# A change to a kernel

A Trainium2 kernel in raw Bass. Each change is traced through the code before it is run; then its result is given, and at the end why.

## The inputs

From the reference program:

~~~python
kernel_name = 'mk_xattn_ffn_d1_seqx_r8_02c0a2'
~~~

The reference program's inputs, by name, type and shape:

~~~text
x: float32 [4, 256, 128]
ctx_512: float32 [4, 64, 64]
L0_xattn_Wk: float32 [128, 128]
L0_xattn_bk: float32 [128]
L0_xattn_Wq: float32 [128, 128]
L0_xattn_bq: float32 [128]
L0_xattn_Wv: float32 [128, 128]
L0_xattn_bv: float32 [128]
L0_xattn_Wck: float32 [64, 128]
L0_xattn_bck: float32 [128]
L0_xattn_Wcq: float32 [128, 128]
L0_xattn_bcq: float32 [128]
L0_xattn_Wcv: float32 [64, 128]
L0_xattn_bcv: float32 [128]
L0_xattn_Wp: float32 [128, 128]
L0_xattn_bp: float32 [128]
L0_ffn_Wr: float32 [128, 32]
L0_ffn_br: float32 [32]
L0_ffn_Wg_s: float32 [128, 64]
L0_ffn_bg_s: float32 [64]
L0_ffn_Wu_s: float32 [128, 64]
L0_ffn_bu_s: float32 [64]
L0_ffn_Wd_s: float32 [64, 128]
L0_ffn_bd_s: float32 [128]
L0_ffn_Wg: float32 [32, 128, 64]
L0_ffn_bg: float32 [32, 64]
L0_ffn_Wu: float32 [32, 128, 64]
L0_ffn_bu: float32 [32, 64]
L0_ffn_Wd: float32 [32, 64, 128]
L0_ffn_bd: float32 [32, 128]
~~~

## The kernel

This version passes the check below. Parts that the changes do not touch are left out, as marked.

~~~python
from contextlib import ExitStack
import concourse.bass as bass
from concourse import mybir
F32 = mybir.dt.float32
F32R = mybir.dt.float32r
BF16 = mybir.dt.bfloat16
ACT = mybir.ActivationFunctionType
ALU = mybir.AluOpType
AX = mybir.AxisListType
P = 128
BATCH, SEQ, C = 4, 256, 128
CTX, CTX_C = 64, 64
HEADS, D = 16, 8
GROUP = 4
GROUPS = HEADS // GROUP
STEPS = BATCH * GROUPS
TOKENS = BATCH * SEQ
CTX_KEYS = BATCH * CTX
TILES = TOKENS // P
CHUNK = 512
CHUNKS = TOKENS // CHUNK
PARTS = 3
QUERY_PARTS, KEY_PARTS = (0, 1, 0), (0, 0, 1)
NORM_GROUPS = ((0, 2), (2, 4), (4, 8))
SHIFT_ROW = PARTS * GROUP * D
ROWS = SHIFT_ROW + GROUP
PART = GROUP * D
RING = 4
EXPERTS, TOP, INNER = 32, 8, 64
SPREADS = 4
SPREAD_UNITS = 4
PAIRS = EXPERTS // 2
UNITS = PAIRS + 1
SHARED = PAIRS
SCALE = float(1.0 / D ** 0.5)
LN_EPS = 1e-5
MASKED = -1e30
TINY = 1.37e-30
BIAS_GATE, BIAS_UP = 0, UNITS
BIAS_Q, BIAS_K, BIAS_CQ, BIAS_CK = range(2 * UNITS, 2 * UNITS + 4)
BIAS_ROWS = 2 * UNITS + 4
ORDER = ((1, BIAS_K), (0, BIAS_Q), (2, BIAS_CQ))
LEAD = 12
LAST = 4
WORK = ([(u, c) for c in range(CHUNKS) for u in range(LEAD)]
        + [(u, c) for u in range(LEAD, UNITS - LAST) for c in range(CHUNKS)]
        + [(u, c) for c in range(CHUNKS) for u in range(UNITS - LAST, UNITS)])
ITEMS = len(WORK)
assert WORK[-1][0] == SHARED
SLOTS = 6
ROUND_STEP = STEPS - SLOTS
FIRST_USE = {u: min(n for n, e in enumerate(WORK) if e[0] == u) for u in range(UNITS)}
ROUND_AT = {n: u for n, u in zip((2, 3, 4, 5, 6, 7, 14, 16, 18, 20, 22), range(SLOTS, UNITS))}
CHUNK_DONE = [max(n for n, e in enumerate(WORK) if e[1] == c) for c in range(CHUNKS)]
assert all(n < FIRST_USE[u] for n, u in ROUND_AT.items()) and len(ROUND_AT) == UNITS - SLOTS
B_NAT0, B_NATC, B_NAT1, B_ST, B_OUT, B_MISC = 0, 1, 2, 4, 6, 7
B_MAX = B_NAT1 + 1
B_GATE, B_UP, B_WIDE = 0, 2, 4
B_QKC, B_VALUE, B_BIAS, B_CK = 4, 7, 2, 3
B_CV = B_OUT
FIRST_BATCHES = 2
def build(nc, x, ctx, w, out):
    with ExitStack() as stack:
        def sb(name, shape, dt=F32, until=None):
            return (until or stack).enter_context(nc.sbuf_tensor(name, shape, dt))
        def sem(name):
            return stack.enter_context(nc.semaphore(name))
        psum = stack.enter_context(nc.psum_tensor("psum", [P, 8, CHUNK], F32))
# ... lines 69 to 121 left out
        top = sb("top", [P, 2, TOP])
# ... lines 123 to 179 left out
        selected = sem("selected")
# ... lines 181 to 184 left out
        v_chain = sem("v_chain")
# ... lines 186 to 203 left out
        max_done = sem("max_done")
        normalized = sem("normalized")
        yT_split = sem("yT_split")
        x1_ready = sem("x1_ready")
# ... lines 208 to 254 left out
        t_out = sem("t_out")
# ... lines 256 to 258 left out
        m_router = sem("m_router")
        t_route = sem("t_route")
        m_gate = sem("m_gate")
        m_up = sem("m_up")
        m_wide = sem("m_wide")
        m_down = sem("m_down")
        t_ffn = sem("t_ffn")
        x_t = x.rearrange("a s c -> (a s) c").rearrange("(t p) c -> p t c", p=P)
        out_t = out.rearrange("a s c -> (a s) c").rearrange("(t p) c -> p t c", p=P)
        def row(v):
            return v.rearrange("(o n) -> o n", o=1)
        def bank(n, cols=CHUNK):
            return psum[:, n, 0:cols]
        def tokens(b, tile=None):
            lo = b * SEQ + (tile or 0) * P
            return slice(lo, lo + (SEQ if tile is None else P))
        TAIL = ("y_turn", "project", "x2_turn", "router")
        tail_at = {0: [("x_pair", FIRST_BATCHES)]}
        for b in range(FIRST_BATCHES, BATCH):
            tail_at[2 * b - 3] = [("keys_queries", b)]
            tail_at[2 * b - 2] = [("cross_values", b)]
        late_at = {}
        between_at = {}
        for b in range(BATCH - 2):
            for n, name in enumerate(TAIL):
                tail_at.setdefault(4 * b + 6 + n, []).append((name, b))
            between_at[4 * b + 8] = [("norm", b)]
        late_at[11] = [("route_turn", 0)]
        late_at[STEPS - 3] = [("y_turn", 2)]
        tail_at[STEPS - 2] = [("project", 2)]
        tail_at[STEPS - 1] = [("route_turn", 1)]
        pe_beside = {(0, "B"): [("attend", STEPS - 1), ("turn_out", STEPS - 2)],
                     (0, "C"): [("x2_turn", 2)],
                     (1, "B"): [("turn_out", STEPS - 1)],
                     (1, "C"): [("router", 2)],
                     (2, "C"): [("y_turn", 3)],
                     (3, "C"): [("project", 3)],
                     (5, "C"): [("route_turn", 2), ("x2_turn", 3)],
                     (6, "C"): [("router", 3)],
                     (LEAD - 2, "B"): [("route_turn", 3)]}
        act_beside = {(0, "B"): [("x2_turn", 2)],
                      (2, "B"): [("router", 2)],
                      (3, "A"): [("y_turn", 3)],
                      (5, "C"): [("route_turn", 2), ("x2_turn", 3)],
                      (7, "B"): [("router", 3)],
                      (LEAD - 2, "B"): [("route_turn", 3)]}
        v_beside = {(0, "C"): [("turn_out", STEPS - 2), ("x2_turn", 2)],
                    (1, "C"): [("turn_out", STEPS - 1), ("router", 2)],
                    (2, "C"): [("top", 2)],
                    (3, "A"): [("y_turn", 3)],
                    (3, "C"): [("project", 3), ("stats", 3)],
                    (4, "A"): [("weights", 2)],
                    (4, "C"): [("norm", 3)],
                    (6, "A"): [("x2_turn", 3)],
                    (6, "C"): [("router", 3)],
                    (7, "C"): [("top", 3)],
                    (8, "C"): [("weights", 3)]}
        RSTD_ITEM = 4
        LAST_ITEM = ITEMS - 1
        POOL_LO = [*range(LEAD), LAST_ITEM - 2]
        VECTOR_LO = [n for n in range(LAST_ITEM) if n not in POOL_LO]
        def projected(b, n, half):
            if n == 0:
                return keys[:, half, tokens(b)]
            return queries[:, half, b, n - 1, :]
        def product_bank(b, n):
            if b < FIRST_BATCHES:
                return bank(B_QKC + n, SEQ)
            half = n % 2
            return psum[:, B_MISC, SEQ * half:SEQ * (half + 1)]
        def value_bank(b):
            half = b >= FIRST_BATCHES
            return psum[:, B_VALUE, SEQ * half:SEQ * (half + 1)]
        def turned_bank(i):
            return {STEPS - 4: B_NAT0, STEPS - 3: B_NATC, STEPS - 2: B_NAT1 + 1, STEPS - 1: B_OUT}.get(i, B_MISC)
        def hi_of(u):
            return w_ffn_hi[:, u, :, :] if u < SLOTS else w_late_hi[:, u - SLOTS, :, :]
        def lo_of(u):
            return w_ffn_lo[:, u, :, :] if u < SLOTS else w_late_lo[:, u - SLOTS, :, :]
        def lo_done(n):
            if n in POOL_LO:
                return pool_lo_done, POOL_LO.index(n) + 1
            return hid_lo_done, VECTOR_LO.index(n) + 1
        def routed(n):
            return sum(u != SHARED for u, _ in WORK[:n])
        def rows_of(n):
            return slice(INNER if WORK[n][0] == SHARED else 0, P)
        HALF = CHUNK // 2
        HALVES = (slice(0, HALF), slice(HALF, CHUNK))
        block = stack.enter_context(nc.Block())
        def rows_of_part(part):
            return slice(part, SHIFT_ROW, PARTS)
        def keys_of(b, g):
            if b == 0 and g:
                return pool_placed_k[g], 48
            return placed_k[b % 2][g], 48 * (b // 2 + (b % 2 == 1 or g == 0))
        def place_keys(eng, b, g, parts=range(PARTS)):
            mine = slice(PART * g, PART * (g + 1))
            for part in parts:
                half = KEY_PARTS[part]
                eng.dma_start(key_rows[rows_of_part(part), b % 2, g, :].bitcast(F32),
                              keys[mine, half, tokens(b)].bitcast(F32)).then_inc(keys_of(b, g)[0], 16)
        def place_queries(eng, b, g, parts=range(PARTS)):
            mine = slice(PART * g, PART * (g + 1))
            for part in parts:
                half = QUERY_PARTS[part]
                eng.dma_start(query_rows[rows_of_part(part), b % 2, g, :, :].bitcast(F32),
                              queries[mine, half, b, :, :].bitcast(F32)).then_inc(placed_q[b % 2][g], 16)
        def place_ctx_keys(eng, g):
            for part, half in enumerate(KEY_PARTS):
                eng.dma_start(ckey_rows[rows_of_part(part), g, :].bitcast(F32),
                              ckeys[PART * g:PART * (g + 1), half, :].bitcast(F32)).then_inc(placed_ck[g], 16)
        def key_block(i, j):
            b, g = divmod(i, GROUPS)
            return (key_blocks[0:ROWS, i % RING, j, :], key_rows[0:ROWS, b % 2, g, :].bitcast(F32),
                    head_mask[0:ROWS, j:j + 1])
        def ckey_block(g, j):
            return (ckey_blocks[0:ROWS, g, :, j, :],
                    ckey_rows[0:ROWS, g, :].rearrange("p (b k) -> p b k", b=BATCH).bitcast(F32),
                    head_mask[0:ROWS, j:j + 1])
# ... lines 379 to 392 left out
        def load_unit(sp, u):
# ... lines 394 to 396 left out
            if u == SHARED:
                sp.dma_start(w_ffn[:, slot, 0, 0:INNER], w["Wg_s"]).then_inc(in_ffn[slot], 16)
                sp.dma_start(w_ffn[:, slot, 0, INNER:P], w["Wu_s"]).then_inc(in_ffn[slot], 16)
                sp.dma_start(w_ffn[INNER:P, slot, 2, :], w["Wd_s"]).then_inc(in_ffn[slot], 16)
                return
            for n, name in enumerate(("Wg", "Wu")):
                sp.dma_start(w_ffn[:, slot, n, :].rearrange("h (e i) -> h e i", e=2),
# ... lines 404 to 408 left out
            def load_x(k):
                lo, hi = NORM_GROUPS[k]
                sp.dma_start(x_sb[:, lo:hi, :], x_t[:, lo:hi, :]).then_inc(in_x[k], 16)
# ... lines 412 to 458 left out
        def _(pool):
            chained = [0]
            def chain(ins):
                chained[0] += 1
                ins.then_inc(g_chain, 1)
                pool.wait_ge(g_chain, chained[0])
# ... lines 465 to 471 left out
            def first_rstd(k):
                lo, hi = NORM_GROUPS[k]
                pool.wait_ge(var_ready, k + 1)
                pool.tensor_tensor(rstd[:, lo:hi], var_eps[:, lo:hi], minus_half[:, 0:hi - lo],
                                   ALU.pow).then_inc(have_rstd, 1)
# ... lines 477 to 502 left out
            def expand_ctx(g):
                pool.wait_ge(placed_ck[g], 48)
                for j in range(GROUP):
                    blocks, rows, mine = ckey_block(g, j)
                    pool.tensor_tensor(blocks, rows, mine.unsqueeze(2).to_broadcast([ROWS, BATCH, CTX]),
                                       ALU.mult).then_inc(pool_ckey_blocks_set, 1)
# ... lines 509 to 513 left out
            def add_bp(b):
                for t in (2 * b, 2 * b + 1):
                    ins = pool.tensor_tensor(x_sb[:, t, :], x_sb[:, t, :], b_wide[:, 2, :], ALU.add)
                ins.then_inc(have_x_bp, 1)
# ... lines 518 to 530 left out
            def split_unit(u):
                pool.wait_ge(ffn_rounded, u + 1)
                pool.tensor_tensor(lo_of(u), w_ffn[:, u % SLOTS, :, :], hi_of(u).bitcast(F32),
                                   ALU.subtract).then_inc(ffn_lo, 1)
            def add_y(i):
                b, g = divmod(i, GROUPS)
                pool.wait_ge(normalized, i + 1)
                if g == 0 and b >= 2:
                    pool.wait_ge(t_y, b - 1)
                pool.tensor_tensor(y_nat[:, b % 2, :, PART * g:PART * (g + 1)],
                                   o_norm[:, i % 2, 0:2 * PART].rearrange("p (t c) -> p t c", t=2),
                                   o_norm[:, i % 2, 2 * PART:4 * PART].rearrange("p (t c) -> p t c", t=2),
                                   ALU.add).then_inc(y_added, 1)
            def tail(name, b):
                if name == "project":
                    pool.wait_ge(var2_ready, b + 1)
                    pool.tensor_tensor(rstd[:, 2 * b:2 * b + 2], var_eps[:, 2 * b:2 * b + 2], minus_half[:, 0:2],
                                       ALU.pow).then_inc(have_rstd, 1)
                    pool.wait_ge(x2_normed, 2 * b + 2)
# ... lines 550 to 591 left out
            def lower_half(n):
                pool.wait_ge(hid_rounded, n + 1)
                if n >= 3:
                    pool.wait_ge(m_down, n - 2)
                pool.tensor_tensor(hid_lo[:, n % 3, :], hid[:, n % 3, :], hid_hi[:, n % 3, :].bitcast(F32),
                                   ALU.subtract).then_inc(pool_lo_done, 1)
# ... lines 598 to 609 left out
        def _(act):
# ... lines 611 to 614 left out
            def expand(i):
                b, g = divmod(i, GROUPS)
                if i == 0:
                    act.wait_ge(have_mask, 1)
                act.wait_ge(*keys_of(b, g))
                if i >= RING:
                    act.wait_ge(m_st, 4 * (i - RING) + 4)
                for j in (2, 3):
                    blocks, rows, mine = key_block(i, j)
                    act.activation(blocks, rows, ACT.Identity, scale=mine).then_inc(a_blocks_set, 1)
            def expand_ctx(g):
                act.wait_ge(placed_ck[g], 48)
                for j in (2, 3):
                    blocks, rows, mine = ckey_block(g, j)
                    act.activation(blocks, rows, ACT.Identity, scale=mine).then_inc(a_ckey_blocks_set, 1)
            def copy_hi(dst, src, done):
                act.copy(dst, src).then_inc(done, 1)
# ... lines 632 to 638 left out
            def round_x(b):
                act.wait_ge(t_x, b + 1)
                copy_hi(xT_hi[:, tokens(b)], bank(b % 2, SEQ), xT_rounded)
            def round_qkc(b, n):
                bias = ORDER[n][1]
                act.wait_ge(m_qkc, 3 * b + max(n, b >= FIRST_BATCHES) + 1)
                act.activation(projected(b, n, 0), product_bank(b, n), ACT.Identity,
                               bias=bias_cols[:, bias:bias + 1]).then_inc(qkc_rounded, 1)
# ... lines 647 to 665 left out
            def shift(i):
                b, g = divmod(i, GROUPS)
                act.wait_ge(t_max, i + 1)
                act.copy(query_rows[SHIFT_ROW:ROWS, b % 2, g, :, :],
                         psum[0:GROUP, B_MAX, :].rearrange("p (s n) -> p s n", s=2)).then_inc(shift_placed, 1)
            def exps(i, parts):
                if i >= 2:
                    act.wait_ge(m_out, i - 1)
                for c in parts:
                    act.wait_ge(m_st, 4 * i + c + 1)
                    act.activation(probs[:, i % 2, c, :], bank(B_ST + c % 2), ACT.Exp,
                                   scale=SCALE).then_inc(exp_done, 1)
            def copy_out(i):
                act.wait_ge(m_out, i + 1)
                if i >= 2:
                    act.wait_ge(t_out, i - 1)
                act.copy(o_sb[:, i % 2, :], bank(B_OUT)).then_inc(o_copied, 1)
            def round_unit(u):
                k = u % SLOTS
                act.wait_ge(in_ffn[k], 48 * (u // SLOTS + 1))
                act.copy(hi_of(u), w_ffn[:, k, :, :]).then_inc(ffn_rounded, 1)
            def tail(name, b):
                if name == "x_pair":
                    act.wait_ge(t_x, b + 1)
                    copy_hi(xT_hi[:, CHUNK:TOKENS], bank(B_MISC), xT_rounded)
                if name == "keys_queries":
                    round_qkc(b, 0)
                    round_qkc(b, 1)
                if name == "cross_values":
                    act.wait_ge(m_v, b + 1)
                    round_qkc(b, 2)
                if name == "y_turn":
                    act.wait_ge(t_y, b + 1)
                    copy_hi(yT_hi[:, :], bank(B_MISC, SEQ), yT_rounded)
                if name == "x2_turn":
                    act.wait_ge(t_x2, b + 1)
                    copy_hi(xT_hi[:, tokens(b)], bank(B_MISC, SEQ), x2T_rounded)
                if name == "route_turn":
                    act.wait_ge(t_route, b + 1)
                    act.copy(routeT[:, tokens(b)], bank(B_MISC, SEQ)).then_inc(routeT_ready, 1)
            def tail_rest(name, b):
                if name == "router":
                    act.wait_ge(logits_ready, b + 1)
                    act.activation(exp_neg[:, :, :], logits[:, :, :], ACT.Exp, scale=-1.0).then_inc(exp_neg_ready, 1)
            def norm(t):
                act.activation(x1[:, t, :], x_sb[:, t, :], ACT.Identity, scale=rstd[:, t:t + 1],
                               bias=neg_mean[:, t:t + 1]).then_inc(x_normed, 1)
# ... lines 713 to 754 left out
            def left_over(n, slot):
                for name, b in act_beside.get((n, slot), ()):
                    if name == "router":
                        act.wait_ge(logits_guarded, b - 1)
                        act.activation(exp_neg[:, :, :], logits[:, :, :], ACT.Silu).then_inc(silu_ready, 1)
                    else:
                        tail(name, b)
# ... lines 762 to 818 left out
        def _(dve):
            chained = [0]
            def chain(ins):
                chained[0] += 1
                ins.then_inc(v_chain, 1)
                dve.wait_ge(v_chain, chained[0])
            def norm_stats(src, tiles, done):
                for k in range(tiles.start, tiles.stop):
                    ins = dve.bn_stats(stats[:, k, :], src[:, k, :])
                chain(ins)
                for k in range(tiles.start, tiles.stop):
                    ins = dve.bn_aggr(moments[:, k, :], stats[:, k, :])
                chain(ins)
                dve.tensor_scalar(var_eps[:, tiles], moments[:, tiles, 1], LN_EPS, None, ALU.add).then_inc(done, 1)
            def lo_half(dst, src, hi, done):
                return dve.tensor_tensor(dst, src, hi.bitcast(F32), ALU.subtract).then_inc(done, 1)
            def stats_of(k):
                dve.wait_ge(in_x[k], 16)
                norm_stats(x_sb, slice(*NORM_GROUPS[k]), var_ready)
            def norm(k):
                dve.wait_ge(have_rstd, k + 1)
                for t in range(*NORM_GROUPS[k]):
                    dve.tensor_scalar(x1[:, t, :], x_sb[:, t, :], moments[:, t, 0:1], rstd[:, t:t + 1],
                                      ALU.subtract, ALU.mult).then_inc(x_normed, 1)
            def expand(i):
                b, g = divmod(i, GROUPS)
                dve.wait_ge(*keys_of(b, g))
                if i >= RING:
                    dve.wait_ge(m_st, 4 * (i - RING) + 4)
                for j in (0, 1):
                    blocks, rows, mine = key_block(i, j)
                    dve.tensor_scalar(blocks, rows, mine, None, ALU.mult).then_inc(v_blocks_set, 1)
            def expand_ctx(g):
                dve.wait_ge(placed_ck[g], 48)
                for j in (0, 1):
                    blocks, rows, mine = ckey_block(g, j)
                    dve.tensor_scalar(blocks, rows, mine, None, ALU.mult).then_inc(v_ckey_blocks_set, 1)
            def lo_weights(n):
                return dve.tensor_tensor(w_qkv_lo[:, n, :], w_qkv[:, n, :], w_qkv_hi[:, n, :].bitcast(F32),
                                         ALU.subtract)
# ... lines 859 to 872 left out
            def value_add(dst, src, which, done):
                dve.tensor_tensor(dst, src, which, ALU.add).then_inc(done, 1)
            def split_x(b):
                dve.wait_ge(xT_rounded, b + 1)
                lo_half(xT_lo[:, tokens(b)], bank(b % 2, SEQ), xT_hi[:, tokens(b)], xT_split)
            def split_qkc(b, n):
                bias = ORDER[n][1]
                dve.wait_ge(qkc_rounded, 3 * b + max(n, b >= FIRST_BATCHES) + 1)
                dve.scalar_tensor_tensor(out=projected(b, n, 1), in0=product_bank(b, n),
                                         scalar=bias_cols[:, bias:bias + 1],
                                         in1=projected(b, n, 0).bitcast(F32),
                                         op0=ALU.add, op1=ALU.subtract).then_inc(qkc_split, 1)
            def values(b):
                dve.wait_ge(m_v, b + 1)
                if b == 0:
                    dve.wait_ge(in_wide, 32)
                    dve.wait_ge(zeroed, 1)
                value_add(value[:, 2 * b:2 * b + 2, :, 0:D],
                          value_bank(b).rearrange("p (t h d) -> p t h d", t=2, h=HEADS),
                          b_wide[:, 0, :].rearrange("p (h d) -> p h d", h=HEADS).unsqueeze(1)
                          .to_broadcast([P, 2, HEADS, D]), have_value)
# ... lines 894 to 914 left out
            def cvalues():
                dve.wait_ge(m_cv, 1)
                dve.wait_ge(zeroed, 3)
                for h in range(2):
                    rows = slice(CTX * h, CTX * (h + 1))
                    src = psum[rows, B_CV, :].rearrange("p (b q e d) -> p b q e d", b=BATCH, e=2, d=D)[:, :, :, h, :]
                    wide = b_wide[rows, 1, :].rearrange("p (q e d) -> p q e d", e=2, d=D)[:, :, h, :]
                    value_add(cvalue[rows, :, :, 32 * h:32 * h + D], src,
                              wide.unsqueeze(1).to_broadcast([CTX, BATCH, HEADS // 2, D]), have_cvalue)
# ... lines 924 to 927 left out
                def tile_0():
                    dve.tensor_reduce(to[:, 0, :], bank(B_NAT0).rearrange("p (j k) -> p j k", j=GROUP),
                                      AX.X, ALU.max).then_inc(max_done, 1)
                def tile_1():
                    dve.tensor_reduce(to[:, 1, :],
                                      psum[:, B_NAT1:B_NAT1 + 2, :].rearrange("p k (j c) -> p j k c", j=GROUP),
                                      AX.XY, ALU.max).then_inc(max_done, 1)
                def context():
                    dve.tensor_reduce(to[:, 2:4, :],
                                      bank(B_NATC).rearrange("p (t j k) -> p t j k", t=2, j=GROUP),
                                      AX.X, ALU.max).then_inc(max_done, 1)
# ... lines 939 to 955 left out
            def normalize(i):
                turned = bank(turned_bank(i)).rearrange("p (j d) -> p j d", d=32)
                dve.wait_ge(t_out, i + 1)
                chain(dve.reciprocal(r_den[:, :].unsqueeze(2), turned[:, :, D:D + 1]))
                if i >= 2:
                    dve.wait_ge(y_added, i - 1)
                dve.tensor_tensor(o_norm[:, i % 2, :].rearrange("p (j d) -> p j d", d=D), turned[:, :, 0:D],
                                  r_den[:, :].unsqueeze(2).to_broadcast([P, 16, D]), ALU.mult)\
                   .then_inc(normalized, 1)
            def tail(name, b):
                mine = slice(2 * b, 2 * b + 2)
                if name == "x_pair":
                    dve.wait_ge(xT_rounded, b + 1)
                    lo_half(xT_lo[:, CHUNK:TOKENS], bank(B_MISC), xT_hi[:, CHUNK:TOKENS], xT_split)
                if name == "keys_queries":
                    split_qkc(b, 0)
                    split_qkc(b, 1)
                if name == "cross_values":
                    split_qkc(b, 2)
                    values(b)
                if name == "y_turn":
                    dve.wait_ge(yT_rounded, b + 1)
                    lo_half(yT_lo[:, :], bank(B_MISC, SEQ), yT_hi[:, :], yT_split)
                if name == "project":
                    dve.wait_ge(m_proj, b + 1)
                    dve.wait_ge(have_x_bp, b + 1)
                    dve.tensor_tensor(x1[:, mine, :], bank(B_MISC, SEQ).rearrange("p (t c) -> p t c", t=2),
                                      x_sb[:, mine, :], ALU.add).then_inc(x1_ready, 1)
                if name == "x2_turn":
                    dve.wait_ge(x2T_rounded, b + 1)
                    lo_half(xT_lo[:, tokens(b)], bank(B_MISC, SEQ), xT_hi[:, tokens(b)],
                            x2T_split)
                if name == "router":
                    dve.wait_ge(m_router, b + 1)
                    dve.tensor_tensor(logits[:, :, :], bank(B_MISC, 2 * EXPERTS).rearrange("p (t e) -> p t e", t=2),
                                      b_r[:, :].unsqueeze(1).to_broadcast([P, 2, EXPERTS]),
                                      ALU.add).then_inc(logits_ready, 1)
            def tail_rest(name, b):
                mine = slice(2 * b, 2 * b + 2)
                if name == "project":
                    dve.wait_ge(x1_ready, b + 1)
                    norm_stats(x1, mine, var2_ready)
                if name == "router" and b >= 2:
                    dve.wait_ge(logits_ready, b + 1)
                    dve.tensor_scalar(logits[:, :, :], logits[:, :, :], TINY, None, ALU.add).then_inc(logits_guarded, 1)
                    dve.wait_ge(logits_guarded, b - 1)
                    chain(dve.reciprocal(r_logits[:, :, :], logits[:, :, :]))
                if name == "router" and b < 2:
                    dve.wait_ge(exp_neg_ready, b + 1)
                    chain(dve.tensor_scalar(exp_neg[:, :, :], exp_neg[:, :, :], 1.0, None, ALU.add))
                    chain(dve.reciprocal(affinity[:, :, :], exp_neg[:, :, :]))
                    best_of()
            def best_of():
                for t in range(2):
                    ins = dve.max(top[:, t, :], affinity[:, t, :])
                chain(ins)
                for t in range(2):
                    dve.match_replace(not_top[:, t, :], top[:, t, :], affinity[:, t, :], -1.0)
            def long_part(name, b):
                mine = slice(2 * b, 2 * b + 2)
                if name == "norm":
                    dve.wait_ge(have_rstd, len(NORM_GROUPS) + b + 1)
                    for t in range(2):
                        k = 2 * b + t
                        dve.tensor_scalar(x2_norm[:, t, :], x1[:, k, :], moments[:, k, 0:1], rstd[:, k:k + 1],
                                          ALU.subtract, ALU.mult).then_inc(x2_normed, 1)
                if name == "top":
                    dve.wait_ge(silu_ready, b - 1)
                    chain(dve.tensor_tensor(affinity[:, :, :], exp_neg[:, :, :], r_logits[:, :, :], ALU.mult))
                    best_of()
                if name == "weights":
                    chain(dve.tensor_reduce(top_sum[:, :], top[:, :, :], AX.X, ALU.add))
                    dve.scalar_tensor_tensor(out=affinity[:, :, :], in0=not_top[:, :, :], scalar=0.0,
                                             in1=affinity[:, :, :], op0=ALU.is_lt, op1=ALU.mult)
                    chain(dve.tensor_scalar(top_sum[:, :], top_sum[:, :], 1e-9, None, ALU.add))
                    chain(dve.reciprocal(r_top[:, :], top_sum[:, :]))
                    chain(dve.tensor_tensor(affinity[:, :, :], affinity[:, :, :],
                                            r_top[:, :].unsqueeze(2).to_broadcast([P, 2, EXPERTS]), ALU.mult))
                    if b >= 2:
                        dve.wait_ge(t_route, b - 1)
                    if b == 0:
                        dve.wait_ge(zeroed, 4)
                    to = route[:, b % 2, :, :]
                    chain(dve.tensor_copy(to[:, :, 0:EXPERTS].bitcast(F32R), affinity[:, :, :]))
                    dve.tensor_tensor(to[:, :, EXPERTS:2 * EXPERTS], affinity[:, :, :], to[:, :, 0:EXPERTS],
                                      ALU.subtract).then_inc(route_ready, 1)
            dve.wait_ge(t_ffn_bias, 1)
# ... lines 1043 to 1047 left out
            maxima(0)
            for n in range(3):
                split_qkc(1, n)
            rest = slice(*NORM_GROUPS[2])
            dve.wait_ge(have_rstd, 3)
            dve.scalar_tensor_tensor(out=neg_mean[:, rest], in0=moments[:, rest, 0], scalar=-1.0, in1=rstd[:, rest],
                                     op0=ALU.mult, op1=ALU.mult).then_inc(have_neg_mean, 1)
            expand(1)
            expand_ctx(1)
            expand(2)
            maxima(1)
            cvalues()
            for i in range(STEPS):
                if i + 3 < STEPS:
                    expand(i + 3)
                if i + 2 < STEPS:
                    maxima(i + 2, i - 2)
                if i == STEPS - 2:
                    tail_rest("router", 1)
                    normalize(i - 2)
                    long_part("weights", 1)
                if i == STEPS - 1:
                    normalize(i - 2)
                    long_part("norm", 2)
                    break
                for name, b in tail_at.get(i, ()):
                    tail(name, b)
                if ("router", 0) in tail_at.get(i - 1, ()):
                    long_part("weights", 0)
                if i != STEPS - 3:
                    for name, b in tail_at.get(i, ()):
                        tail_rest(name, b)
                for name, b in late_at.get(i, ()):
                    tail(name, b)
                if i == 6:
                    dve.wait_ge(w_qkv_rounded, 3)
                    lo_half(w_qkv_lo[:, 4, :], w_qkv[:, 4, :], w_qkv_hi[:, 4, :], w_qkv_split)
                    dve.wait_ge(w_r_rounded, 1)
                    lo_half(w_r_lo[:, :], w_r[:, :], w_r_hi[:, :], w_r_split)
                    dve.wait_ge(b_down_rounded, 1)
                    lo_half(b_down_lo[:, :], b_down[:, :], b_down_hi[:, :], b_down_split)
            def residual(c, part, turned, done):
                first = (CHUNK * c + part.start) // P
                tiles = slice(first, first + (part.stop - part.start) // P)
                dve.wait_ge(t_ffn, done)
                dve.tensor_tensor(result[:, tiles, :], turned.rearrange("p (t h) -> p t h", h=C),
                                  x1[:, tiles, :], ALU.add).then_inc(result_ready, 1)
            def left_over(n, slot):
                for name, b in v_beside.get((n, slot), ()):
                    if name == "turn_out":
                        normalize(b)
                    elif name == "stats":
                        tail_rest("project", b)
                    elif name in ("top", "weights", "norm"):
                        long_part(name, b)
                    else:
                        tail(name, b)
                        if name == "router":
                            tail_rest(name, b)
            def lower_half(n):
                dve.wait_ge(hid_rounded, n + 1)
                dve.wait_ge(m_down, n - 2)
                k, rows = n % 3, rows_of(n)
                lo_half(hid_lo[rows, k, :], hid[rows, k, :], hid_hi[rows, k, :], hid_lo_done)
# ... lines 1112 to 1148 left out
            for h, part in enumerate(HALVES):
                residual(1, part, bank(h, HALF), 2 + h)
        def turn_ffn(pe, part, to, nth):
            pe.wait_ge(ffnT_copied, nth)
            for k in range((part.stop - part.start) // P):
                ins = pe.transpose(to[:, P * k:P * (k + 1)], ffnT[:, part.start + P * k:part.start + P * (k + 1)],
                                   ident[:, :])
            ins.then_inc(t_ffn, 1)
        @block.tensor
        def _(pe):
            misc_read = []
            def take_misc(reader, count):
                if misc_read:
                    pe.wait_ge(*misc_read.pop())
                if reader:
                    misc_read.append((reader, count))
            def product3(dst, w_hi, w_lo, x_hi, x_lo, start=True, stop=True):
                pe.matmul(dst, w_hi, x_hi, start=start, stop=False, skip_group_check=True)
                pe.matmul(dst, w_hi, x_lo, start=False, stop=False, skip_group_check=True)
                return pe.matmul(dst, w_lo, x_hi, start=False, stop=stop, skip_group_check=True)
            def turn_x(b):
                if b >= 2:
                    pe.wait_ge(xT_split, b - 1)
                for k in range(2):
                    pe.wait_ge(x_normed, 2 * b + k + 1)
                    ins = pe.transpose(psum[:, b % 2, P * k:P * (k + 1)], x1[:, 2 * b + k, :], ident[:, :])
                ins.then_inc(t_x, 1)
# ... lines 1176 to 1190 left out
            def project_qkc(b, n):
                tensor = ORDER[n][0]
                product3(product_bank(b, n), w_qkv_hi[:, tensor, :], w_qkv_lo[:, tensor, :],
                         xT_hi[:, tokens(b)], xT_lo[:, tokens(b)]).then_inc(m_qkc, 1)
            def project_values(b):
                for k in range(2):
                    t = tokens(b, k)
                    ins = product3(value_bank(b)[:, P * k:P * (k + 1)], xT_hi[:, t], xT_lo[:, t], w_qkv_hi[:, 3, :],
                                   w_qkv_lo[:, 3, :])
                ins.then_inc(m_v, 1)
            def run_idle(count, to):
                for _ in range(count):
                    pe.matmul(bank(to), fill[:, 0:P], fill[:, :], start=True, stop=True, skip_group_check=True)
            pe.wait_ge(fill_set, 1)
            run_idle(5, B_OUT)
            pe.wait_ge(have_ident, 1)
            pe.wait_ge(in_ctx, 16)
            for h in range(2):
                ins = pe.transpose(psum[0:CTX_C, B_VALUE, P * h:P * (h + 1)], ctx_sb[:, h, :], ident[:, :])
            ins.then_inc(t_ctx, 1)
            run_idle(4, B_OUT)
            turn_x(0)
            run_idle(2, B_OUT)
            pe.wait_ge(have_ctxT, 1)
            pe.wait_ge(in_w_ck, 16)
# ... lines 1216 to 1228 left out
            def context_values():
                pe.wait_ge(in_w_cv, 16)
                for b in range(BATCH):
                    ins = pe.matmul(psum[:, B_CV, C * b:C * (b + 1)], ctxT[:, b, :, :], w_ctx[:, 1, :], start=True,
                                    stop=True)
                ins.then_inc(m_cv, 1)
            def natural(i, output=-1):
                b, g = divmod(i, GROUPS)
                KR = SHIFT_ROW
# ... lines 1238 to 1246 left out
                blocks = key_blocks[0:KR, i % RING, :, :]
                def masked(to, q, k):
                    diagonal = q == k
                    if diagonal:
                        pe.matmul(to, ident_bf[:, :], causal[:, :, :], start=True, stop=False, skip_group_check=True)
                    return pe.matmul(to, query_rows[0:KR, b % 2, g, 0, P * q:P * (q + 1)],
                                     blocks[:, :, P * k:P * (k + 1)],
                                     start=not diagonal, stop=True, skip_group_check=True)
                def tile_1():
                    masked(bank(B_NAT1), 1, 0)
                    if i:
                        pe.wait_ge(shift_placed, i)
                    masked(bank(B_MAX), 1, 1).then_inc(m_nat, 1)
                masked(bank(B_NAT0), 0, 0).then_inc(m_nat, 1)
                if i == 0:
                    pe.wait_ge(have_ffn_bias, 1)
# ... lines 1263 to 1268 left out
                for t in range(2):
                    ins = pe.matmul(psum[:, B_NATC, SEQ * t:SEQ * (t + 1)],
                                    query_rows[0:KR, b % 2, g, 1, P * t:P * (t + 1)],
                                    ckey_blocks[0:KR, g, b, :, :], start=True, stop=True)
# ... lines 1273 to 1277 left out
            def turn_max(i):
                if i == 0:
                    pe.wait_ge(have_value, FIRST_BATCHES)
                if i < 2:
                    run_idle(2, B_MISC)
                if i == 2:
                    pe.wait_ge(have_cvalue, 2)
                    run_idle(2, B_OUT)
                pe.wait_ge(max_done, 3 * i + 3)
                for n in range(4):
# ... lines 1288 to 1290 left out
            def scores(i, c):
                b, g = divmod(i, GROUPS)
                if c == 0:
                    pe.wait_ge(shift_placed, i + 1)
                if i or c >= 2:
                    pe.wait_ge(exp_done, 4 * i + c - 1)
                to = B_ST + c % 2
                if c < 2:
                    for j in range(2):
                        ins = pe.matmul(psum[:, to, SEQ * j:SEQ * (j + 1)],
                                        key_blocks[0:ROWS, i % RING, 2 * c + j, 0:P],
                                        query_rows[0:ROWS, b % 2, g, 0, :], start=True, stop=True)
                if c == 2:
                    for j in range(GROUP):
                        ins = pe.matmul(psum[:, to, P * j:P * (j + 1)], key_blocks[0:ROWS, i % RING, j, P:SEQ],
                                        query_rows[0:ROWS, b % 2, g, 0, P:SEQ], start=True, stop=True)
                if c == 3:
                    for j in range(2):
                        ins = pe.matmul(psum[:, to, SEQ * j:SEQ * (j + 1)],
                                        ckey_blocks[0:ROWS, g, b, 2 * j:2 * j + 2, :].rearrange("p j k -> p (j k)"),
                                        query_rows[0:ROWS, b % 2, g, 1, :], start=True, stop=True)
                ins.then_inc(m_st, 1)
            def attend_self(i):
                b, g = divmod(i, GROUPS)
                if i:
                    pe.wait_ge(o_copied, i)
                else:
                    pe.wait_ge(have_cvalue, 2)
                pe.wait_ge(have_value, b + 1)
                pe.wait_ge(selected, 2 * i + 1)
                for j in range(GROUP):
                    pe.matmul(psum[32 * j:32 * j + D + 1, B_OUT, 0:SEQ], value[:, 2 * b, GROUP * g + j, :],
                              probs[:, i % 2, j // 2, SEQ * (j % 2):SEQ * (j % 2 + 1)], start=True, stop=False,
                              skip_group_check=True)
                pe.wait_ge(selected, 2 * i + 2)
                for j in range(GROUP):
                    pe.matmul(psum[32 * j:32 * j + D + 1, B_OUT, P:SEQ], value[:, 2 * b + 1, GROUP * g + j, :],
                              probs[:, i % 2, 2, P * j:P * (j + 1)], start=False, stop=True, skip_group_check=True)
            def attend_context(i):
                b, g = divmod(i, GROUPS)
                pe.wait_ge(exp_done, 4 * i + 4)
                for j in range(2):
                    ins = pe.matmul(psum[64 * j:64 * j + 32 + D + 1, B_OUT, SEQ:2 * SEQ],
                                    cvalue[:, b, 2 * g + j, :], probs[:, i % 2, 3, SEQ * j:SEQ * (j + 1)],
                                    start=False, stop=True, skip_group_check=True)
                ins.then_inc(m_out, 1)
            def turn_out(i):
                pe.wait_ge(o_copied, i + 1)
                to = turned_bank(i)
                if to == B_MISC:
                    take_misc(normalized, i + 1)
                for n in range(4):
                    ins = pe.transpose(psum[:, to, P * n:P * (n + 1)], o_sb[:, i % 2, P * n:P * (n + 1)],
                                       ident[:, :])
                ins.then_inc(t_out, 1)
            def tail(name, b):
                reader = {"x_pair": xT_split, "keys_queries": qkc_split, "cross_values": have_value, "y_turn": yT_split, "project": x1_ready,
                          "x2_turn": x2T_split, "router": logits_ready,
                          "route_turn": routeT_ready}[name]
                take_misc(reader, 3 * b + 2 if name == "keys_queries" else b + 1)
                if name == "x_pair":
                    pe.wait_ge(x_normed, TILES)
                    for k in range(2 * b, TILES):
                        ins = pe.transpose(psum[:, B_MISC, P * (k % 4):P * (k % 4 + 1)], x1[:, k, :], ident[:, :])
                    ins.then_inc(t_x, 1)
                if name == "keys_queries":
                    pe.wait_ge(xT_split, FIRST_BATCHES + 1)
                    project_qkc(b, 0)
                    project_qkc(b, 1)
                if name == "cross_values":
                    project_qkc(b, 2)
                    project_values(b)
                if name == "y_turn":
                    pe.wait_ge(y_added, 4 * b + 4)
                    for t in range(2):
                        ins = pe.transpose(psum[:, B_MISC, P * t:P * (t + 1)], y_nat[:, b % 2, t, :], ident[:, :])
                    ins.then_inc(t_y, 1)
                if name == "project":
                    pe.wait_ge(yT_split, b + 1)
                    pe.wait_ge(w_qkv_split, 3)
                    for t in range(2):
                        mine = slice(P * t, P * (t + 1))
                        ins = product3(psum[:, B_MISC, mine], yT_hi[:, mine], yT_lo[:, mine], w_qkv_hi[:, 4, :],
                                       w_qkv_lo[:, 4, :])
                    ins.then_inc(m_proj, 1)
                if name == "x2_turn":
                    pe.wait_ge(x2_normed, 2 * b + 2)
                    for t in range(2):
                        ins = pe.transpose(psum[:, B_MISC, P * t:P * (t + 1)], x2_norm[:, t, :], ident[:, :])
                    ins.then_inc(t_x2, 1)
                if name == "router":
                    pe.wait_ge(x2T_split, b + 1)
                    pe.wait_ge(w_r_split, 1)
                    for t in range(2):
                        ins = product3(psum[:, B_MISC, EXPERTS * t:EXPERTS * (t + 1)], xT_hi[:, tokens(b, t)],
                                       xT_lo[:, tokens(b, t)], w_r_hi[:, :], w_r_lo[:, :])
                    ins.then_inc(m_router, 1)
                if name == "route_turn":
                    pe.wait_ge(route_ready, b + 1)
                    for t in range(2):
                        ins = pe.transpose(psum[:, B_MISC, P * t:P * (t + 1)], route[:, b % 2, t, :], ident[:, :])
                    ins.then_inc(t_route, 1)
            natural(0)
            project(1)
            turn_max(0)
            for i in range(STEPS):
# ... lines 1397 to 1412 left out
                else:
# ... lines 1414 to 1420 left out
                    scores(i, 3)
                for name, b in tail_at.get(i, ()):
                    tail(name, b)
                if i and i + 2 < STEPS:
                    attend_self(i - 1)
                    attend_context(i - 1)
                for name, b in late_at.get(i, ()):
                    tail(name, b)
            def left_over(n, slot):
                for name, b in pe_beside.get((n, slot), ()):
                    if name == "attend":
                        attend_self(b)
                        attend_context(b)
                    elif name == "turn_out":
                        turn_out(b)
                    else:
                        tail(name, b)
            def project_gate(n):
# ... lines 1439 to 1443 left out
                if n < 2:
                    pe.wait_ge(normalized, STEPS - 3 + n)
                if n >= 2:
                    pe.wait_ge(gate_done, n - 1)
# ... lines 1448 to 1451 left out
            def spread_routes(n):
                u, c = WORK[n]
                if u == 0:
                    pe.wait_ge(routeT_ready, 2 * c + 2)
                if n >= 2:
                    pe.wait_ge(hid_done, n - 1)
                pe.matmul(bank(B_WIDE + n % 2), spread[:, u, :], routeT[:, c * CHUNK:(c + 1) * CHUNK], start=True,
                          stop=True).then_inc(m_wide, 1)
            pe.wait_ge(b_down_split, 1)
            for n in range(ITEMS + 2):
                if n < ITEMS:
# ... lines 1463 to 1467 left out
                    if u != SHARED:
                        if n == 1:
                            pe.wait_ge(normalized, STEPS - 1)
                        if n >= 2:
                            pe.wait_ge(gated_done, routed(n - 1))
# ... lines 1473 to 1479 left out
                if n >= 2:
# ... lines 1481 to 1485 left out
                    if u == 0:
                        if c:
                            take_misc(None, 0)
                        else:
                            pe.wait_ge(normalized, STEPS)
                        pe.matmul(y, b_down_hi[:, :], routeT[:, cols], start=True, stop=False, skip_group_check=True)
                        pe.matmul(y, b_down_lo[:, :], routeT[:, cols], start=False, stop=False, skip_group_check=True)
# ... lines 1493 to 1509 left out
NAMES = {
# ... lines 1511 to 1513 left out
def kernel(**inputs):
# ... lines 1515 to 1519 left out
    def declare(name):
        a = np.ascontiguousarray(inputs[name])
        arrays[f"in_{name}"] = a
        return nc.dram_tensor(f"in_{name}", a.shape, mybir.dt.from_np(a.dtype), kind="ExternalInput").ap()
# ... lines 1524 to 1526 left out
    out = nc.dram_tensor("out_x", (BATCH, SEQ, C), F32, kind="ExternalOutput").ap()
# ... lines 1528 to 1531 left out
~~~

## The check

Each version is built for the chip and then run in the instruction-level simulator with its race detector on. The run must end, and the outputs must be finite and agree with the reference within bounds. A version can fail by a data race, a semaphore race, a deadlock, NaN or inf, wrong values, a read of memory that it has not written, or a refusal by the build. The simulator fills memory that was never written with NaN and refuses most reads of bytes that still belong to an earlier tile.

## Change 1, to the kernel above

~~~diff
--- before.py
+++ after.py
@@ -283,7 +283,7 @@
             for n, name in enumerate(TAIL):
                 tail_at.setdefault(4 * b + 6 + n, []).append((name, b))
             between_at[4 * b + 8] = [("norm", b)]
-        late_at[11] = [("route_turn", 0)]
+        late_at[12] = [("route_turn", 0)]
         late_at[STEPS - 3] = [("y_turn", 2)]
         tail_at[STEPS - 2] = [("project", 2)]
         tail_at[STEPS - 1] = [("route_turn", 1)]
@@ -293,15 +293,15 @@
                      (1, "C"): [("router", 2)],
                      (2, "C"): [("y_turn", 3)],
                      (3, "C"): [("project", 3)],
-                     (5, "C"): [("route_turn", 2), ("x2_turn", 3)],
-                     (6, "C"): [("router", 3)],
-                     (LEAD - 2, "B"): [("route_turn", 3)]}
+                     (6, "C"): [("route_turn", 2), ("x2_turn", 3)],
+                     (7, "C"): [("router", 3)],
+                     (LEAD - 1, "B"): [("route_turn", 3)]}
         act_beside = {(0, "B"): [("x2_turn", 2)],
                       (2, "B"): [("router", 2)],
                       (3, "A"): [("y_turn", 3)],
-                      (5, "C"): [("route_turn", 2), ("x2_turn", 3)],
-                      (7, "B"): [("router", 3)],
-                      (LEAD - 2, "B"): [("route_turn", 3)]}
+                      (6, "C"): [("route_turn", 2), ("x2_turn", 3)],
+                      (8, "B"): [("router", 3)],
+                      (LEAD - 1, "B"): [("route_turn", 3)]}
         v_beside = {(0, "C"): [("turn_out", STEPS - 2), ("x2_turn", 2)],
                     (1, "C"): [("turn_out", STEPS - 1), ("router", 2)],
                     (2, "C"): [("top", 2)],
@@ -309,10 +309,10 @@
                     (3, "C"): [("project", 3), ("stats", 3)],
                     (4, "A"): [("weights", 2)],
                     (4, "C"): [("norm", 3)],
-                    (6, "A"): [("x2_turn", 3)],
-                    (6, "C"): [("router", 3)],
-                    (7, "C"): [("top", 3)],
-                    (8, "C"): [("weights", 3)]}
+                    (7, "A"): [("x2_turn", 3)],
+                    (7, "C"): [("router", 3)],
+                    (8, "C"): [("top", 3)],
+                    (9, "C"): [("weights", 3)]}
         RSTD_ITEM = 4
         LAST_ITEM = ITEMS - 1
         POOL_LO = [*range(LEAD), LAST_ITEM - 2]
@@ -330,7 +330,7 @@
             half = b >= FIRST_BATCHES
             return psum[:, B_VALUE, SEQ * half:SEQ * (half + 1)]
         def turned_bank(i):
-            return {STEPS - 4: B_NAT0, STEPS - 3: B_NATC, STEPS - 2: B_NAT1 + 1, STEPS - 1: B_OUT}.get(i, B_MISC)
+            return {STEPS - 4: B_NAT0, STEPS - 3: B_NATC, STEPS - 2: B_NAT1 + 1}.get(i, B_OUT)
         def hi_of(u):
             return w_ffn_hi[:, u, :, :] if u < SLOTS else w_late_hi[:, u - SLOTS, :, :]
         def lo_of(u):
@@ -1072,11 +1072,13 @@
                     break
                 for name, b in tail_at.get(i, ()):
                     tail(name, b)
-                if ("router", 0) in tail_at.get(i - 1, ()):
+                if i == 10:
+                    tail_rest("router", 0)
+                for name, b in tail_at.get(i, ()):
+                    if name != "router":
+                        tail_rest(name, b)
+                if i == 11:
                     long_part("weights", 0)
-                if i != STEPS - 3:
-                    for name, b in tail_at.get(i, ()):
-                        tail_rest(name, b)
                 for name, b in late_at.get(i, ()):
                     tail(name, b)
                 if i == 6:
@@ -1316,6 +1318,8 @@
                     pe.wait_ge(o_copied, i)
                 else:
                     pe.wait_ge(have_cvalue, 2)
+                if 1 <= i < STEPS - 3:
+                    pe.wait_ge(normalized, i)
                 pe.wait_ge(have_value, b + 1)
                 pe.wait_ge(selected, 2 * i + 1)
                 for j in range(GROUP):
@@ -1337,8 +1341,6 @@
             def turn_out(i):
                 pe.wait_ge(o_copied, i + 1)
                 to = turned_bank(i)
-                if to == B_MISC:
-                    take_misc(normalized, i + 1)
                 for n in range(4):
                     ins = pe.transpose(psum[:, to, P * n:P * (n + 1)], o_sb[:, i % 2, P * n:P * (n + 1)],
                                        ident[:, :])
~~~

### Trace

**Step 1. The diff.**
- `late_at`: `("route_turn", 0)` moves from 11 to 12 (PE, ScalarE and VectorE index it; B_MISC, `route_ready`, `t_route`, `routeT_ready`).
- `pe_beside`, `act_beside`: `route_turn 2`, `x2_turn 3`, `router 3` and `route_turn 3` each move one item later.
- `v_beside`: `x2_turn 3`, `router 3`, `top 3` and `weights 3` each move one item later.
- `turned_bank`: steps 0 to 11 turn into B_OUT (bank 6) instead of B_MISC (7); 12, 13, 14 and 15 stay in banks 0, 1, 3 and 6.
- VectorE loop: `tail_rest("router", 0)` goes from i=9 to 10, `long_part("weights", 0)` from 10 to 11; other rests stay.
- `attend_self`: new `pe.wait_ge(normalized, i)` for 1 <= i < 13.
- `turn_out`: `take_misc(normalized, i + 1)` goes.

Partly left out: `maxima`, `natural`, the heads of the PE and ScalarE loops, `project_gate`.

**Step 2. Can the turn overwrite B_OUT before ScalarE has read it?** `turn_out(i)` first runs `pe.wait_ge(o_copied, i + 1)`, which `copy_out(i)` increments after `act.copy(o_sb..., bank(B_OUT))`. For i=0 that is `o_copied` 1, for i=11 it is 12. ScalarE is finished with the bank before the transposes write it.

**Step 3. Can attention overwrite B_OUT while VectorE still reads the turned values?** `normalize(i)` waits `t_out` i+1, reads all of bank 6, and increments `normalized` on its second reader, after the chained reciprocal. `attend_self(i)` is called for i-1 in iteration i.
- `attend_self(0)`: no turn precedes it.
- `attend_self(1)`: `normalized` >= 1, so `normalize(0)` is over.
- `attend_self(7)`: >= 7, so `normalize(6)` is over.
- `attend_self(12)`: 12 < STEPS-3 = 13, waits >= 12, so `normalize(11)` is over; it is the last step in B_OUT before the final one.
- `attend_self(14)` and `(15)` follow turns of 13 and 14, which sit in banks 1 and 3; the turn of 12 sits in bank 0.

`copy_out(i+1)` waits for the later attention, so ScalarE and VectorE never read bank 6 together. The range of the new wait is exact.

**Step 4. Does the new wait close a cycle?** PE iteration i runs `attend_self(i - 1)` after the tails and needs `normalize(i-2)`. VectorE calls `maxima(i + 2, i - 2)` in iteration i before its tails. `natural` has an `output` argument, so the turn of i-2 appears to sit there; its body is not printed.

The old code is a help: a turn in B_MISC left `(normalized, i + 1)` in `misc_read`, and the next tail popped it. Tails exist on PE in iterations 2, 3, 4 and 6 through 13, all before the attention of the same iteration. PE therefore already stopped on that count there; only iteration 5 is a new stopping place. In it VectorE needs `natural(7)`, `expand(8)` with `m_st` 20 (scores of step 4) and `y_added` for an earlier step, none of which needs `attend_self(4)`. `o_copied` 4 is required by `attend_self(4)` itself. No cycle follows from the printed lines.

**Step 5. Does B_MISC remain guarded without the removed call?** Each tail still pops the previous reader. Sequence: x_pair leaves `xT_split` 3; keys_queries 2 leaves `qkc_split` 8; cross_values 2 leaves `have_value` 3; keys_queries 3 pops it; later tails form the same chain. `values(b)` follows `split_qkc(b, 2)` on VectorE, so `have_value` covers both halves. For copies with two readers, the VectorE reader waits on the ScalarE one (`yT_rounded`, `x2T_rounded`). Iteration 12: x2_turn 1 leaves `x2T_split` 2, route_turn 0 pops it and leaves `routeT_ready` 1, router 1 pops that. No turn uses the bank now, so nothing is left unlisted.

**Step 6. Accumulation bits and stale rows in bank 6.** The Trainium skill's PSUM page says `first_mm` clears the bits over the bank on the quadrants written. The four self matmuls with `start=True` do so for all four quadrants, so the transposes' bits do not make the context matmuls add. Columns P:SEQ are set by the first group and accumulate as intended.

`copy_out` reads whole rows, including rows 9 to 31 of each quadrant in the self columns, which attention does not write. They now hold transposed finite values, a permutation of earlier contents rather than sums, so they cannot grow. Their transposed columns are outside `turned[:, :, 0:D]` and `D:D + 1`. No unwritten bytes are added, since the turn fills all 512 columns.

**Step 7. Router 0 and weights 0 one iteration later.** At i=9 VectorE writes `logits`; at 10 `tail_rest("router", 0)` waits `exp_neg_ready` 1 and makes `affinity`, `top`, `not_top`; at 11 `weights` uses them. Router 1 writes `logits` at i=13, after `exp_neg_ready` 1 was seen; ScalarE's second exp waits `logits_ready` 2, after the first `exp_neg` was consumed through `chain`. `affinity` is rewritten at 14. The `match_replace` result precedes a chained reduce before its read.

At i=11 project 1 still gets its `tail_rest` before weights; at 13 router is skipped by name, and at 14 project 2 keeps its rest. `STEPS - 2` still runs router 1's rest. The counts stay one per batch.

**Step 8. Route turn 0.** VectorE raises `route_ready` 1 at i=11; PE waits for it late in iteration 12, after x2_turn 1. ScalarE raises `routeT_ready` 1, then 2 from route_turn 1 at 15. `weights 2` waits `t_route` 1, long past. No order is inverted.

**Step 9. The items shifted by one.** PE x2_turn 3 (6,C) needs `x2_normed` 8 from norm 3 at (4,C); ScalarE copies at (6,C); VectorE splits at (7,A); PE router at (7,C); VectorE logits and guard at (7,C); ScalarE Silu at (8,B); top at (8,C); weights at (9,C), waiting `t_route` 2. The mutual gaps equal the earlier ones.

Route_turn 3 now falls at (11,B). `spread_routes(12)` is the first chunk-1 use, with `routeT_ready` 4. Its waits `hid_done` n-1 and the neighbouring `gated_done, routed(n - 1)` place it in iteration 12, after slot B of 11. The chunk-1 down product of item 12 runs at n=14 and pops `routeT_ready` 4 with `take_misc(None, 0)`. The margin is one item, and it suffices. Slot positions inside the loop are not printed.

**Step 10. Weighing.** No fault was reached. The riskiest access is the transposes and `normalize` reads in B_OUT next to attention; `pe.wait_ge(normalized, i)` together with `o_copied` closes both directions. The remaining doubt is a cycle through unseen loop heads, made small by the earlier wait at nearly the same place. The forecast is a pass.

Verdict before the run: it passes the check (chance of passing: 84 in 100).

### Result

The version passed the check. It also gave the right result on a Trainium2 chip.

## Why change 1 passed

A near version failed with a data race:

~~~text
PsumBankConflict: PSUM bank conflict (core 0): PE WRITE(psum) and the earlier DVE READ(psum) both use PSUM bank 6, partitions 0-31, and nothing orders them: the earlier instruction is DVE instruction #83 and engine PE is only synchronized with DVE instructions through #78.
Prior Instruction I-1410 : DVE Reciprocal wait:S[t_out]>=1 out=[dt.float32@r_den_set:[[16, 128], [1, 16]]] in=[dt.float32@psum_set+3080:[[4096, 128], [32, 16]]]  update:S[v_chain]++1
[cut]
~~~

From that version to this one:

~~~diff
--- before.py
+++ after.py
@@ -1319,5 +1319,5 @@
                 else:
                     pe.wait_ge(have_cvalue, 2)
-                if 1 < i < STEPS - 3:
+                if 1 <= i < STEPS - 3:
                     pe.wait_ge(normalized, i)
                 pe.wait_ge(have_value, b + 1)
~~~

The easiest place to break is bank 6, which attention outputs and the turned outputs of steps 0 to 11 now share. `turn_out(i)` waits `o_copied` i+1, so ScalarE has read the bank first. `normalize(i)` then reads it twice, in the reciprocal and in the `tensor_tensor` that increments `normalized`. The next attention overwrites it. The printed `if 1 <= i < STEPS - 3: pe.wait_ge(normalized, i)` holds `attend_self(i)` until `normalize(i-1)` has finished: `attend_self(1)` needs `normalized` 1, and `attend_self(12)` needs 12. Later turns go to banks 0, 1 and 3, or come after the last attention.

The near version has `1 < i`, so only `attend_self(1)` loses its wait. Its message fits: PE writes bank 6, partitions 0-31, and the earlier read is a DVE Reciprocal with `wait:S[t_out]>=1`, which is `normalize(0)`. The message does not print the PE instruction; it is likely the first matmul of `attend_self(1)`. PE was synchronized with DVE only through #78, before #83.

The deciding rule is the message's: two engines on one PSUM bank and quadrant need an order. The Trainium skill's PSUM page says the same and calls it a hardware error. In the kernel before the change those turns used B_MISC, guarded by the removed `take_misc(normalized, i + 1)`.

The trace in hindsight. The forecast was right, and step 3 decided it by testing the new wait from `attend_self(1)` to `attend_self(12)`; the near run confirms the lower bound. Step 3 is false that `attend_self(15)` follows the turn of 14: `pe_beside` at `(0, "B")` lists `("attend", STEPS - 1)` before `("turn_out", STEPS - 2)`. This is harmless, since that turn goes to bank 3.

Step 9 is false in "The mutual gaps equal the earlier ones": norm 3 stays at (4,C) while PE's x2_turn 3 moves from (5,C) to (6,C), so that gap grows from one item to two. This is harmless. Step 9 also has no support for its claim that the waits `hid_done` and `gated_done` "place it in iteration 12": waits do not place a call, and the call to `spread_routes` is left out, so the margin of one item rested on a guess.

Step 4 rested on where `turn_out` stands inside left-out lines. The pass settles its doubt about a cycle in the simulated run.

To carry over. When a PSUM turn moves into a bank that the next step's matmuls overwrite, check that PE waits for the last reader at every step that follows such a turn, the first included.
